# A change to a kernel

A Trainium2 kernel in raw Bass. Each change is traced through the code before it is run; then its result is given, and at the end why.

## The inputs

From the reference program:

~~~python
kernel_name = 'mk_decoder_postln_d2_seqx_r4_fa11b4'
~~~

The reference program's inputs, by name, type and shape:

~~~text
x: float32 [16, 256, 256]
ctx_512: float32 [16, 120, 128]
L0_attn_splat_centers: float32 [16, 16, 16]
L0_attn_splat_deltas: float32 [16, 16, 16]
L0_attn_splat_log_scales: float32 [16, 16]
L0_attn_splat_log_amplitudes: float32 [16, 16]
L0_attn_movement_scale: float32 []
L0_attn_temperature: float32 []
L0_attn_qkv_w: float32 [768, 256]
L0_attn_out_w: float32 [256, 256]
L0_xattn_Wq: float32 [256, 256]
L0_xattn_Wkv: float32 [512, 128]
L0_xattn_Wo: float32 [256, 256]
L0_ffn_router_w: float32 [256, 8]
L0_ffn_router_b: float32 [8]
L0_ffn_expert_w: float32 [8, 256, 256]
L0_ffn_expert_b: float32 [8, 256]
L1_attn_w_qkv: float32 [256, 768]
L1_attn_b_qkv: float32 [768]
L1_attn_w_out: float32 [256, 256]
L1_attn_b_out: float32 [256]
L1_xattn_ln1_g: float32 [256]
L1_xattn_ln1_b: float32 [256]
L1_xattn_ln2_g: float32 [256]
L1_xattn_ln2_b: float32 [256]
L1_xattn_a1_wq: float32 [16, 256, 32]
L1_xattn_a1_wk: float32 [16, 256, 32]
L1_xattn_a1_wv: float32 [16, 256, 32]
L1_xattn_a1_li1_w: float32 [512, 256]
L1_xattn_a1_li1_b: float32 [256]
L1_xattn_a1_lnx_g: float32 [256]
L1_xattn_a1_lnx_b: float32 [256]
L1_xattn_a1_lny_g: float32 [256]
L1_xattn_a1_lny_b: float32 [256]
L1_xattn_a1_ln3_g: float32 [256]
L1_xattn_a1_ln3_b: float32 [256]
L1_xattn_a1_li2_w: float32 [256, 1024]
L1_xattn_a1_li2_b: float32 [1024]
L1_xattn_a1_li3_w: float32 [1024, 256]
L1_xattn_a1_li3_b: float32 [256]
L1_xattn_a2_wq: float32 [16, 256, 32]
L1_xattn_a2_wk: float32 [16, 128, 32]
L1_xattn_a2_wv: float32 [16, 128, 32]
L1_xattn_a2_li1_w: float32 [512, 256]
L1_xattn_a2_li1_b: float32 [256]
L1_xattn_a2_lnx_g: float32 [256]
L1_xattn_a2_lnx_b: float32 [256]
L1_xattn_a2_lny_g: float32 [128]
L1_xattn_a2_lny_b: float32 [128]
L1_xattn_a2_ln3_g: float32 [256]
L1_xattn_a2_ln3_b: float32 [256]
L1_xattn_a2_li2_w: float32 [256, 1024]
L1_xattn_a2_li2_b: float32 [1024]
L1_xattn_a2_li3_w: float32 [1024, 256]
L1_xattn_a2_li3_b: float32 [256]
L1_ffn_expert_sel: float32 [16, 256]
L1_ffn_keys: float32 [16, 256, 64]
L1_ffn_values: float32 [16, 64, 256]
L1_ffn_route_scale: float32 [1]
~~~

## The kernel

This version passes the check below. Parts that the changes do not touch are left out, as marked.

~~~python
from contextlib import ExitStack
import concourse.bass as bass
from concourse import mybir
F32 = mybir.dt.float32
F16 = mybir.dt.float16
BF16 = mybir.dt.bfloat16
ALU = mybir.AluOpType
ACT = mybir.ActivationFunctionType
AX = mybir.AxisListType
P = 128
BATCH, TOK, DM, CTX_TOK, CTX_DIM = 16, 256, 256, 120, 128
LANES = 3
SETS = 2
HEADS = 16
NT = TOK // P
KT = DM // P
EPS = 1e-5
EXPERTS, TOP_EXPERTS, TOP_DIM, TOP_K = 8, 16, 64, 4
HID = 1024
NEG = -1.0e30
LOW, MARK = -3.0e38, 3.0e38
RING = 3
PBUF = 4
PBUF32 = 2
MBUF = 4
# ... lines 26 to 32 stand in the diff
EXACT_LAG = 2
PV_LAG = 4
class Attn:
    def __init__(self, name, dim, keys, scale, causal=False, keep_after=False, splat=False):
        self.name, self.dim, self.keys, self.scale = name, dim, keys, scale
        self.causal, self.keep_after, self.splat = causal, keep_after, splat
        self.tiles = HEADS * dim // P
# ... lines 40 to 53 left out
class Counts:
    def __init__(self):
        self.increments, self.awaited = {}, {}
    def one(self, sem):
        self.increments[sem.num] = self.increments.get(sem.num, 0) + 1
        return 1
    def sent(self, sem):
        return self.increments.get(sem.num, 0)
    def upcoming(self, engine, sem, n=1):
        key = (str(engine.engine), sem.num)
        self.awaited[key] = self.awaited.get(key, 0) + n
        return self.awaited[key]
# ... lines 66 to 73 left out
def phase_order():
    phases, at, started = [], {}, 0
    for lane in LANE_ORDER:
        k, b = at.get(lane, (len(ATTNS), None))
# ... lines 78 to 80 left out
        at[lane] = k + 1, b
    return phases
LANE = {b: lane for _, b, lane in phase_order()}
PHASES = [(k, b) for k, b, _ in phase_order()]
PHASE = {kb: p for p, kb in enumerate(PHASES)}
NEXT = {b: min((n for n in LANE if n > b and LANE[n] == LANE[b]), default=None) for b in LANE}
ORDER = [(k, b, h) for k, b in PHASES for h in heads_of(ATTNS[k])]
STEPS = len(ORDER) + PV_LAG
TAIL = len(ATTNS)
def low_on_pool(g):
    return g % PAIR == 1 and not ATTNS[ORDER[g][0]].keep_after
def ends_group(a, h):
    return h % a.group == a.group - 1 or h == HEADS - 1
CHAINS = [(k, b) for k in range(TAIL + 1) for b in range(BATCH)]
TURNS = 4
TURNS_OF_PHASE = HEADS // PAIR * TURNS
# ... lines 97 to 112 left out
def places(k, b):
    if k > 0:
        first = PHASE[k - 1, b] + 1
        for stage, at in EARLY[k]:
            yield stage, first * TURNS_OF_PHASE + at
    last = PHASE[k, b] - 1 if k < TAIL else first + 1
    late = LATE_SOON[k] if k > 0 and last == first else LATE.get(k, LATE_OTHER)
    for stage, at in late:
        yield stage, last * TURNS_OF_PHASE + at
PLACE = {(chain, stage): at for chain in CHAINS for stage, at in places(*chain)}
FIRST_CHAIN = (0, PHASES[0][1])
def has_stage(engine, stage):
    if stage in VECTOR_ONLY:
        return engine == "vector"
    return stage != "ctx" or engine in ("vector", "gpsimd")
def timetable(engine):
    table = {}
    for (chain, stage), at in sorted(PLACE.items(), key=lambda item: (item[1], item[0][0][0])):
        if chain != FIRST_CHAIN and has_stage(engine, stage):
            table.setdefault(at, []).append(chain)
    return table
TIMETABLE = {engine: timetable(engine) for engine in ENGINES}
def turn(engine, between, n, m):
    for chain in TIMETABLE[engine].get(n // PAIR * TURNS + m, ()):
        next(between[chain])
def finish(engine, between):
    for at in sorted(TIMETABLE[engine]):
        if at >= STEPS // PAIR * TURNS:
            for chain in TIMETABLE[engine][at]:
                next(between[chain])
def z_of(k, b):
    return (PHASE[k - 1, b] + 1) % 2
def decoder(nc, io, out):
    with ExitStack() as ctx:
        def sb(name, shape, dt=F32):
            return ctx.enter_context(nc.sbuf_tensor(name, shape, dt))
        def semaphore(name):
            return ctx.enter_context(nc.semaphore(name))
        def pair(name, tiles, n, partitions=P):
            return sb(name, [partitions, 2, tiles, n], F16)
        w_qkv0 = pair("w_qkv0", KT, 3 * DM)
# ... lines 154 to 158 left out
        w_exp = pair("w_exp", EXPERTS * KT, DM)
# ... lines 160 to 186 left out
        ident_h = sb("ident_h", [P, P], F16)
# ... lines 188 to 199 left out
        x = [sb(f"x{s}", [P, NT, DM]) for s in range(LANES)]
        xa = [sb(f"xa{s}", [P, NT, DM]) for s in range(LANES)]
        z = [sb(f"z{s}", [P, NT, DM]) for s in range(2)]
        cx = [sb(f"cx{s}", [P, CTX_DIM]) for s in range(LANES)]
        cxT = [t[:, 0:CTX_TOK] for t in cx]
# ... lines 205 to 216 left out
        xT, yT, xoT = inT[:, :, 0:KT, :], inT[:, :, KT:2 * KT, :], oT[:, :, 0:KT, :]
# ... lines 218 to 243 left out
        staged = [semaphore(f"staged{b}") for b in range(STAGING)]
        high_made = semaphore("high_made")
        low_made = semaphore("low_made")
        s_const = semaphore("s_const")
        a_full, v_full, o_full = semaphore("a_full"), semaphore("v_full"), semaphore("o_full")
        a_done, v_done, o_done = semaphore("a_done"), semaphore("v_done"), semaphore("o_done")
        x_in = [semaphore(f"x{s}_in") for s in range(LANES)]
        c_in = [semaphore(f"c{s}_in") for s in range(LANES)]
# ... lines 252 to 257 left out
        z_ready = [semaphore(f"z_ready{s}") for s in range(LANES)]
# ... lines 259 to 268 left out
        out_done = [semaphore(f"out{s}_done") for s in range(2)]
        counts = Counts()
        one, sent, upcoming, bank_of = counts.one, counts.sent, counts.upcoming, counts.bank_of
        def load(e, i, dst, src):
            e.dma_start(dst, src).then_inc(w_ready[i], 16)
            w_count[i] += 16
        def rows(ap, kt):
# ... lines 276 to 286 stand in the diff
            step_t, step_n = max(1, 512 // n), min(n, 512)
            for t in range(0, tiles, step_t):
                nt = min(step_t, tiles - t)
# ... lines 290 to 295 stand in the diff
        for n in range(EXPERTS):
            add_weight(w_exp, io["expert_w"][n], n * KT)
        for w, name in ((w_qkv2, "qkv2"), (w_o2, "o2")):
            add_weight(w, io[name])
        for a in range(2):
            for w, name in ((w_aq, f"wq{a}"), (w_ak, f"wk{a}"), (w_av, f"wv{a}"), (w_li1, f"li1_{a}"),
                            (w_li2, f"li2_{a}"), (w_li3, f"li3_{a}")):
# ... lines 303 to 311 stand in the diff
                load(e, 0, dlt[:, 1], io["deltas_t"].rearrange("(t p) d -> p t d", p=P))
                load(e, 0, s_small[:, 0:2], io["log_scales"])
                load(e, 0, s_small[:, 2:4], io["log_amps"])
                load(e, 0, s_small[:, 4:5], spread_row(io["movement"]))
                load(e, 0, s_small[:, 5:6], spread_row(io["temperature"]))
                load(e, 0, p32[0:EXPERTS, 1, 0:DM], io["expert_b"])
                load(e, 1, r_router[:, :], spread_row(io["router_b"]))
                load(e, 1, bq2[:, :], io["bqkv2"])
                for r, name in enumerate(("bo2", "li1_b0", "li1_b1", "li3_b0", "li3_b1")):
                    load(e, 0, p32[BROW + r:BROW + r + 1, 0, 0:DM], io[name].rearrange("(a n) -> a n", a=1))
                load(e, 1, r_route[:, :], spread_row(io["route"]))
                for a in range(2):
                    for dst, src in ((gx, "lnx_g"), (bx, "lnx_b"), (gy, "lny_g"), (by, "lny_b"),
                                     (g3, "ln3_g"), (b3, "ln3_b"), (b_li2, "li2_b")):
                        load(e, 1, dst[a][:, :], io[f"{src}{a}"])
# ... lines 327 to 336 stand in the diff
            def _(e):
                g = nc.gpsimd
                made = [0]
                def step(instruction):
                    made[0] += 1
                    instruction.then_inc(s_const, 1)
                    e.wait_ge(s_const, made[0])
                for t in (ident, ident_h, mask_k, mask_q):
# ... lines 345 to 347 left out
                for t in (ident, ident_h):
# ... lines 349 to 372 left out
                step(g.memset(pv[:, :, :], -1.0))
                step(g.memset(gm[:, :, :], 0.0))
            n_const = len("ident ident_h mask_k mask_q".split()) + 4 + 2 + 6
            s_act = semaphore("s_act")
            s_dv = semaphore("s_dv")
            @block.scalar
            def _(e):
# ... lines 380 to 389 stand in the diff
                made = [0]
                def step(instruction):
                    made[0] += 1
                    instruction.then_inc(s_dv, 1)
                    e.wait_ge(s_dv, made[0])
                e.wait_ge(s_const, n_const)
                e.wait_ge(w_ready[0], w_count[0])
# ... lines 397 to 399 left out
                step(v.tensor_tensor(s_small[:, 6:8], s_small[:, 6:8], s_small[:, 6:8], ALU.mult))
                step(v.tensor_scalar(s_small[:, 6:8], s_small[:, 6:8], 1e-8, None, ALU.add))
                step(v.reciprocal(s_small[:, 6:8], s_small[:, 6:8]))
                step(v.tensor_scalar(inv_var[:, :], s_small[:, 6:8], -0.5, None, ALU.mult))
                step(v.tensor_scalar(s_small[:, 10:11], s_small[:, 10:11], 1.0, None, ALU.add))
                step(v.reciprocal(s_small[:, 10:11], s_small[:, 10:11]))
                step(v.tensor_scalar(dlt[:, :, :, :], dlt[:, :, :, :], s_small[:, 10:11], 0.2, ALU.mult, ALU.mult))
                step(v.tensor_tensor(cen[:, :, :, :], cen[:, :, :, :], dlt[:, :, :, :], ALU.add))
                step(v.tensor_tensor(dlt[:, 0], cen[:, 0], cen[:, 0], ALU.mult))
                step(v.tensor_reduce(w_bias[:, :], dlt[:, 0], AX.X, ALU.add))
                step(v.tensor_tensor(w_bias[:, :], w_bias[:, :], inv_var[:, :], ALU.mult))
                step(v.tensor_scalar(s_small[:, 5:6], s_small[:, 5:6], 0.1, 10.0, ALU.max, ALU.min))
                step(v.reciprocal(s_small[:, 5:6], s_small[:, 5:6]))
                step(v.tensor_scalar(s_small[:, 8:10], s_small[:, 8:10], s_small[:, 5:6], None, ALU.mult))
                for o in range(2):
                    step(v.tensor_reduce(parity[:, o:o + 1], block16[:, o::2, 0], AX.X, ALU.add))
                    step(v.tensor_scalar(k_scale[:, o], s_small[:, 8:10], parity[:, o:o + 1], None, ALU.mult))
                step(v.tensor_scalar(cen[:, 1], cen[:, 1], -2.0, None, ALU.mult))
                for t in range(KT):
                    step(v.tensor_tensor(minus2c[:, t].rearrange("p (h s) -> p h s", s=16), block16[:, :, :],
                                         cen[:, 1, t:t + 1, :].broadcast_to([P, 8, 16]), ALU.mult))
                step(v.tensor_scalar(b_rows[:, 0, :], p32[BROW:BROW + 5, 0, 0:DM], W_SCALE, None, ALU.mult))
                step(v.scalar_tensor_tensor(b_rows[:, 1, :], p32[BROW:BROW + 5, 0, 0:DM], W_SCALE, b_rows[:, 0, :],
                                            ALU.mult, ALU.subtract))
                step(v.tensor_scalar(g_rows[:, 0, :], p32[GROW:GROW + 2, 0, :], W_SCALE, None, ALU.mult))
                step(v.scalar_tensor_tensor(g_rows[:, 1, :], p32[GROW:GROW + 2, 0, :], W_SCALE, g_rows[:, 0, :],
                                            ALU.mult, ALU.subtract))
# ... lines 427 to 437 stand in the diff
                return freed[what]
            def was_split(*what):
                return ready[what]
            def has_high(*what):
                return high.get(what, freed[what])
            def low_made_of(g):
                on_pool = low_on_pool(g)
                return pp_ready if on_pool else ps_ready, sum(low_on_pool(m) == on_pool for m in range(g + 1))
            def loads_of(b):
                return sum(LANE[n] == LANE[b] for n in range(b + 1))
# ... lines 448 to 450 left out
            def _(e):
                mm = nc.tensor.matmul
# ... lines 453 to 471 left out
                def product_of_banks(o, stationary, moving, halves, start):
                    for half, split_half in enumerate(halves):
                        if split_half is not None:
                            e.wait_ge(*was_split(*split_half))
                        for n in (2 * half, 2 * half + 1):
                            for a_, b_ in PARTS:
                                last = mm(o, stationary(a_, n), moving(b_, n), start=start and (n, a_, b_) == (0, 0, 0),
                                          stop=half == 1 and n == 3 and (a_, b_) == PARTS[-1])
                    return last
                def product(o, stationary, moving, n_in, more=False, start=True, low=None, x_moves=True):
                    highs = [(n, a_, b_) for n in range(n_in) for a_, b_ in ((0, 0), (1, 0) if x_moves else (0, 1))]
                    lows = [(n, 0, 1) if x_moves else (n, 1, 0) for n in range(n_in)]
                    for n, a_, b_ in highs:
                        mm(o, stationary(a_, n), moving(b_, n), start=start and (n, a_, b_) == (0, 0, 0), stop=False)
                    if low is not None:
                        e.wait_ge(*was_split(*low))
                    for n, a_, b_ in lows:
                        last = mm(o, stationary(a_, n), moving(b_, n), start=False, stop=n == n_in - 1 and not more)
# ... lines 490 to 496 stand in the diff
                    if after is not None:
                        stream(ps, meanwhile)
                        e.wait_ge(*after)
                    for f in range(n_feat):
                        for t in range(NT):
                            c = (first + f) * P
                            last = nc.tensor.transpose(ps[:, f * TOK + t * P:f * TOK + t * P + P],
                                                       src[:, t, c:c + P], ident[:, :])
                    last.then_inc(a_full, one(a_full))
                def to_xT(src, normed, *what, by="dve"):
                    if by == "act":
# ... lines 508 to 514 stand in the diff
                            ready[(*what, 0)] = ready[what]
                            times["split"] += 1
                            ready[what] = ready[(*what, 2)] = split_done, times["split"]
                    for m in range(0, tiles, 2):
                        ps = slot("a", *what, by=by)
                        freed[(*what, m)] = freed[what]
                        for i in range(2):
                            c = col + (m + i) * P
                            last = product(ps[:, i * TOK:i * TOK + n_tok],
                                           lambda wp, n: ws[:, wp, n, c:c + P],
                                           lambda xp, n: src[:, xp, n, 0:n_tok], n_in,
# ... lines 526 to 531 stand in the diff
                        if bias is not None:
                            for part in range(2):
                                mm(o, ident_h[BROW:BROW + 5, BROW + bias:BROW + bias + 1].broadcast_to([5, n]), b_rows[:, part, :],
                                   start=part == 0, stop=False)
                        if halves is not None:
                            last = product_of_banks(o, lambda xp, m: src[:, xp, m, t0:t0 + n],
                                                    lambda wp, m: ws[:, wp, k0 + m, col:col + cols],
                                                    halves if i == 0 else (None, None), bias is None)
                            continue
                        last = product(o, lambda xp, m: src[:, xp, m, t0:t0 + n],
                                       lambda wp, m: ws[:, wp, k0 + m, col:col + cols], n_in,
                                       start=bias is None, low=low if i == 0 else None, x_moves=False)
# ... lines 544 to 546 left out
                def values(a, ws, col, src, n_in, *what):
                    if a.dim == 16:
                        token_major(ws, col, 256, src, n_in, a.key_tiles, "a", *what, by="dve")
                    else:
                        for tile in a.key_tiles:
                            token_major(ws, col, 512, src, n_in, [tile], "a", *what, by="dve")
                def row_scores(pair):
# ... lines 554 to 560 left out
                    for i in range(NT):
                        n = P if a.causal and i == 0 else a.keys
                        for g, ps in zip(pair, banks):
                            t, q0, kx = a.at(ORDER[g][2])
                            last = mm(ps[:, i * TOK:i * TOK + n], qT[s][q0:q0 + 32, 0, t, i * P:i * P + P],
# ... lines 566 to 568 left out
                    if a.causal:
                        for ps in banks:
                            for c in (0, P):
                                mm(ps[:, c:c + P], ident_h[:, :], mask_q[:, c:c + P], start=False, stop=False)
                            mm(ps[:, TOK + P:2 * TOK], ident_h[:, :], mask_q[:, 0:P], start=False, stop=True
                               ).then_inc(v_full, one(v_full))
                def exact_scores(pair):
                    k, b, _ = ORDER[pair[0]]
                    a, s = ATTNS[k], PHASE[k, b] % SETS
                    banks = [slot("a", "p", g) for g in pair]
                    e.wait_ge(*moved("max", pair[-1]))
                    for j, (k0, n) in enumerate(a.key_tiles):
                        i0 = j * P if a.causal else 0
                        for kp, qp in PARTS:
                            for g, ps in zip(pair, banks):
                                t, q0, kx = a.at(ORDER[g][2])
                                mm(ps[0:n, j * TOK:j * TOK + TOK - i0], kT[s][q0:q0 + 32, kp, kx, k0:k0 + n],
# ... lines 586 to 588 left out
                    for g, ps in zip(pair, banks):
                        h = ORDER[g][2]
                        rows = ps[0:n, :].rearrange("p (j c) -> p j c", j=NT)
                        if a.causal:
                            blocks = rows[:, :, 0:P]
                            mm(blocks, ident_h[:, :], mask_k[:, :].rearrange("p (a n) -> p a n", a=1
                                                                             ).broadcast_to([P, NT, P]),
                               start=False, stop=False)
                        for i in range(NT):
# ... lines 598 to 602 left out
                            moving = ident_h[:, :]
# ... lines 604 to 607 left out
                            last = mm(o, negm[:, h * NT + i:h * NT + i + 1].broadcast_to([P, n]), moving,
                                      start=False, stop=i == NT - 1)
                        last.then_inc(a_full, one(a_full))
                def weighted_values(g):
# ... lines 612 to 624 left out
                    for i in range(NT):
                        c = i * TOK + (h % a.group) * (D + 1)
                        o = o_bank[group % 2][:, c:c + D + 1]
                        if a.keep_after:
                            for part in range(2):
                                mm(o, pr(part, P, i * P), zero_one[:, :], start=part == 0, stop=False)
                            if i == 0:
                                for pp, vp in PARTS:
                                    mm(o, pr(pp, P, TOK), val[s][:, vp, HEADS + h, :], start=False, stop=False)
                            else:
                                for part in range(2):
                                    mm(o, pr(part, P, TOK + P), zero_one[:, :], start=False, stop=False)
                            for pp, vp in PARTS:
                                last = mm(o_bank[group % 2][:, c:c + D], probm[:, pp, g % MBUF, i, :],
# ... lines 639 to 642 left out
                        for j in js:
                            n = a.key_tiles[j][1]
                            c1 = j * TOK + i * P - (j * P if a.causal else 0)
                            for pp, vp in PARTS:
                                last = mm(o, pr(pp, n, c1), val[s][0:n, vp, j * HEADS + h, 32 - D:33],
# ... lines 648 to 652 left out
                def gates_transposed(chosen, k, b):
# ... lines 654 to 656 left out
                    for part in range(2):
                        for t in range(NT):
                            c = part * TOK + t * P
                            last = mm(ps[0:16, c:c + P], gm_parts[:, part, t, :], ident_h[:, :],
                                      start=True, stop=True)
                    last.then_inc(a_full, one(a_full))
                def gain_rows(i):
                    ps = slot("v", "gain")
                    for part in range(2):
                        last = mm(ps[:, :], ident_h[GROW:GROW + 2, GROW + i:GROW + i + 1].broadcast_to([2, P]),
                                  g_rows[:, part, :], start=part == 0, stop=part == 1)
                    last.then_inc(v_full, one(v_full))
                def hidden_layer(w1, w2, name, k, b, xT, hidT, bias=None, gates=None, low=None):
                    for part in range(2):
# ... lines 671 to 675 left out
                        if gates is not None:
                            for m in range(part * 4, part * 4 + 4, 2):
                                ps = slot("v", "mix")
                                for i in range(2):
                                    for p_ in range(2):
                                        last = mm(ps[:, i * TOK:(i + 1) * TOK], gates[:, m + i, :], gmT[:, p_, :],
# ... lines 682 to 689 left out
                def between_attentions(k, b):
# ... lines 691 to 710 left out
                    if k == 2:
# ... lines 712 to 717 left out
                        for n in range(EXPERTS):
                            if n in (1, 4):
                                yield
                            if n == 1:
                                e.wait_ge(*moved("gmT", k, b))
# ... lines 723 to 740 left out
                    if k == 5:
# ... lines 742 to 748 left out
                        e.wait_ge(*moved("gmT", k, b))
# ... lines 750 to 752 left out
                    if k == 0:
                        e.wait_ge(x_in[s], 16 * loads_of(b))
# ... lines 755 to 811 left out
            def _(e):
# ... lines 813 to 826 left out
                def to_features(ps, high, at, gain=None, offset=None):
# ... lines 828 to 831 left out
                    for f in range(KT):
                        for dst in (high[:, 0, f, :], raw[:, at + f, :]):
                            last = act(dst, src[:, f, :], ACT.Identity, bias=offset[:, f:f + 1],
                                       scale=1.0 if gain is None else gain[:, f:f + 1])
# ... lines 836 to 862 left out
                def value_tiles(a, s):
                    cols = HEADS * a.dim
# ... lines 865 to 869 left out
                def exponentials(g):
# ... lines 871 to 876 left out
                    cols = TOK * len(a.key_tiles) - (P if a.causal else 0)
                    act(p32[0:n, g % PBUF32, 0:cols], ps[0:n, 0:cols], ACT.Exp, bias=p_log[0:n, :], scale=a.scale)
                    act(prob[0:n, 0, g % PBUF, 0:cols], ps[0:n, 0:cols], ACT.Exp, bias=p_log[0:n, :],
                        scale=a.scale).then_inc(a_done, one(a_done))
                def hidden_layer(k, name, function, bias=None):
                    for part in range(2):
                        at = next_half()
                        for m in range(0, 4, 2):
                            e.wait_ge(a_full, upcoming(e, a_full))
                            ps = ring_a[bank_of(e, a_full)]
                            if bias is None:
                                last = act(raw[:, at + m:at + m + 2, :], ps[:, :].rearrange("p (t n) -> p t n", t=2),
                                           function, scale=1 / W_SCALE)
# ... lines 890 to 897 left out
                def between_attentions(k, b):
# ... lines 899 to 914 left out
                    if k == 2:
# ... lines 916 to 924 left out
                        act(gmT[:, :, :], ring_a[bank_of(e, a_full)][0:16, :].rearrange("p (c n) -> p c n", c=2),
                            ACT.Copy).then_inc(a_done, one(a_done))
# ... lines 927 to 936 left out
                    if k == 5:
# ... lines 938 to 940 left out
                        act(ex[:, :, :], ring_a[bank_of(e, a_full)][:, 0:NT * TOP_EXPERTS].rearrange(
                            "p (t n) -> p t n", t=NT), ACT.Exp, scale=-1 / W_SCALE).then_inc(a_done, one(a_done))
                        yield
                        e.wait_ge(a_full, upcoming(e, a_full))
                        act(gmT[:, :, :], ring_a[bank_of(e, a_full)][0:16, :].rearrange("p (c n) -> p c n", c=2),
                            ACT.Copy).then_inc(a_done, one(a_done))
# ... lines 947 to 952 left out
                    else:
# ... lines 954 to 961 left out
                        if i == 1:
                            e.wait_ge(a_full, upcoming(e, a_full))
                            ps = ring_a[bank_of(e, a_full)]
                            for dst in (yT[:, 0, 0, 0:CTX_TOK], raw[:, at + 2, 0:CTX_TOK]):
                                last = act(dst, ps[:, 0:CTX_TOK], ACT.Identity, bias=by[i][:, 0:1],
                                           scale=gy[i][:, 0:1])
# ... lines 968 to 1009 left out
            def _(e):
# ... lines 1011 to 1027 left out
                def norm_end(number, src, dst, ready=dve_step, n=P, nt=NT):
                    i = (number - 1) % 2
                    e.wait_ge(rstd_ready, number)
                    for t in range(nt):
                        signal = dve_step if t < nt - 1 else ready
                        v.tensor_scalar(dst[0:n, t, :], src[0:n, t, :], mv[i][0:n, t, 0:1], rstd[i][0:n, t:t + 1],
                                        ALU.subtract, ALU.mult).then_inc(signal, one(signal))
                    e.wait_ge(dve_step, sent(dve_step))
                    e.wait_ge(ready, sent(ready))
                def gain(s):
                    e.wait_ge(v_full, upcoming(e, v_full))
                    rows = ring_v[bank_of(e, v_full)][:, :].rearrange("p (c a n) -> p c a n", c=2, a=1)
                    for c, op, done in ((0, ALU.mult, dve_step), (1, ALU.add, v_done)):
                        v.scalar_tensor_tensor(xa[s][:, :, :], rows[:, c].broadcast_to([P, NT, DM]), 1 / W_SCALE,
                                               xa[s][:, :, :], ALU.mult, op).then_inc(done, one(done))
# ... lines 1043 to 1045 left out
                def split(src, high, low, scale=None):
# ... lines 1047 to 1050 left out
                    v.tensor_scalar(high, src, scale, None, ALU.mult).then_inc(dve_step, one(dve_step))
                    e.wait_ge(dve_step, sent(dve_step))
                    return v.scalar_tensor_tensor(low, src, scale, high, ALU.mult, ALU.subtract)
                def next_half(*what):
                    e.wait_ge(*moved(*what))
# ... lines 1056 to 1099 left out
                def split_values(a, k, b):
                    s = PHASE[k, b] % SETS
                    cols = HEADS * a.dim
# ... lines 1103 to 1117 left out
                def low_exponentials(g):
                    a = ATTNS[ORDER[g][0]]
                    e.wait_ge(*moved("p", g))
                    rows = a.key_tiles[0][1]
                    cols = TOK * len(a.key_tiles) - (P if a.causal else 0)
                    low_part(prob[0:rows, 1, g % PBUF, 0:cols], p32[0:rows, g % PBUF32, 0:cols],
                             prob[0:rows, 0, g % PBUF, 0:cols]).then_inc(ps_ready, one(ps_ready))
# ... lines 1125 to 1140 left out
                def add_bank(dst, other, scale=1 / W_SCALE):
                    e.wait_ge(v_full, upcoming(e, v_full))
                    ps = ring_v[bank_of(e, v_full)][:, :].rearrange("p (t n) -> p t n", t=NT)
                    v.scalar_tensor_tensor(dst[:, :, :], ps, scale, other[:, :, :],
                                           ALU.mult, ALU.add).then_inc(v_done, one(v_done))
                    e.wait_ge(v_done, sent(v_done))
                def hidden_layer(name, k, b, hidT, dst, gated=False):
                    for part in range(2):
# ... lines 1149 to 1152 left out
                        for m in (0, 2):
                            e.wait_ge(*moved(name + str(part), k, b, m))
                            tiles = raw[:, at + m:at + m + 2, :]
# ... lines 1156 to 1165 left out
                def choose_best():
                    e.wait_ge(v_full, upcoming(e, v_full))
                    v.scalar_tensor_tensor(
# ... lines 1169 to 1171 left out
                        ALU.mult, ALU.add).then_inc(v_done, one(v_done))
# ... lines 1173 to 1177 left out
                    v.tensor_scalar(nmax[:, :], top8[:, :, 0], -1.0, None, ALU.mult).then_inc(nmax_ready, one(nmax_ready))
# ... lines 1179 to 1186 left out
                    for t in range(NT):
                        v.tensor_scalar(gm[:, t, 0:EXPERTS], gm[:, t, 0:EXPERTS], gate[:, t:t + 1],
                                        None, ALU.mult).then_inc(dve_step, one(dve_step))
# ... lines 1190 to 1194 left out
                def choose_four(k, b):
                    e.wait_ge(*moved("sel", k, b))
# ... lines 1197 to 1212 left out
                    v.tensor_scalar(gate[:, :], gate[:, :], r_route[:, 0:1], None, ALU.mult).then_inc(dve_step, one(dve_step))
                    v.scalar_tensor_tensor(gm[:, :, :], mr[:, :, 0:16], 2.0, pe16[:, :, 0:16],
                                           ALU.is_equal, ALU.mult).then_inc(dve_step, one(dve_step))
# ... lines 1216 to 1225 left out
                def between_attentions(k, b):
# ... lines 1227 to 1264 left out
                    if k == 2:
# ... lines 1266 to 1269 left out
                        for n in range(EXPERTS):
# ... lines 1271 to 1276 left out
                            for t in range(NT):
                                signal = dve_step if t < NT - 1 else v_done
                                v.scalar_tensor_tensor(x[s][:, t, :], ps[:, t * DM:(t + 1) * DM],
                                                       gmw[:, t, n:n + 1], x[s][:, t, :],
                                                       ALU.mult, ALU.add).then_inc(signal, one(signal))
# ... lines 1282 to 1287 left out
                    if k == 4:
                        e.wait_ge(c_in[s], 16 * 2 * loads_of(b))
# ... lines 1290 to 1294 left out
                    if k >= 4:
# ... lines 1296 to 1300 left out
                        if k == 4:
                            number = norm_begin(xa[s])
                            yield
                            norm_end(number, xa[s], xa[s])
                            gain(s)
                            number = norm_begin(xa[s])
                            yield
                            norm_end(number, xa[s], zk, z_ready[s])
                            yield
                        else:
                            v.tensor_tensor(flat(zk), flat(x[s]), flat(xa[s]), ALU.add).then_inc(x_free, one(x_free))
# ... lines 1312 to 1332 left out
                    if k == 1:
                        e.wait_ge(c_in[s], 16 * (2 * loads_of(b) - 1))
                        split(cxT[s], yT[:, 0, 0, 0:CTX_TOK], yT[:, 1, 0, 0:CTX_TOK]
# ... lines 1336 to 1341 left out
                    else:
                        at = next_half("yT", k, b)
                        low_part(xT[:, 1], raw[:, at:at + KT, :], xT[:, 0]).then_inc(dve_step, one(dve_step))
                        low_part(yT[:, 1, 0, 0:CTX_TOK], raw[:, at + 2, 0:CTX_TOK], yT[:, 0, 0, 0:CTX_TOK]
                                 ).then_inc(split_done, one(split_done))
                    yield
                    for what in ("q", "k"):
                        if a.splat:
                            at = next_half(what + "_raw", k, b)
                            v.tensor_tensor(raw[:, at + KT:at + 2 * KT, :], raw[:, at:at + 2, :],
                                            raw[:, at:at + 2, :], ALU.mult).then_inc(split_done, one(split_done))
# ... lines 1353 to 1361 left out
                for _ in between[FIRST_CHAIN]:
                    pass
                for n in range(0, STEPS, PAIR):
# ... lines 1365 to 1379 left out
            def _(e):
# ... lines 1381 to 1386 left out
                def low_exponentials(m):
                    a = ATTNS[ORDER[m][0]]
                    e.wait_ge(*moved("p", m))
                    n = a.key_tiles[0][1]
                    cols = TOK * len(a.key_tiles) - (P if a.causal else 0)
                    g.tensor_tensor(prob[0:n, 1, m % PBUF, 0:cols], p32[0:n, m % PBUF32, 0:cols],
                                    prob[0:n, 0, m % PBUF, 0:cols], ALU.subtract).then_inc(pp_ready, one(pp_ready))
# ... lines 1394 to 1403 left out
                def between_attentions(k, b):
                    s = LANE[b]
                    if k > 0:
                        yield
                        root()
                        if k >= 4:
                            g.tensor_tensor(xa[s][:, :, :], xa[s][:, :, :], xs,
# ... lines 1411 to 1443 left out
                for _ in between[FIRST_CHAIN]:
                    pass
                for n in range(0, STEPS, PAIR):
                    turn("gpsimd", between, n, 0)
                    for head in (n - EXACT_LAG, n - EXACT_LAG + 1):
                        if 0 <= head < len(ORDER) and low_on_pool(head):
                            low_exponentials(head)
                        if 0 <= head < len(ORDER) and ATTNS[ORDER[head][0]].keep_after:
# ... lines 1452 to 1471 stand in the diff
                    fetch(cx[LANE[b]][0:CTX_TOK, :], io["ctx"][b], c_in[LANE[b]])
                def send(b):
# ... lines 1474 to 1484 stand in the diff
                        fetch_x(following, b)
                    if (k, stage) == (TAIL, "r3"):
                        send(b)
                    if (k, stage) == (1, "xT"):
                        fetch_ctx(b)
                    if (k, stage) == (4, "xT") and following is not None:
                        fetch_ctx_t(following, b)
                for s in range(2):
                    e.wait_ge(out_done[s], 16 * sum(z_of(TAIL, b) == s for b in range(BATCH)))
def laid_out(i):
# ... lines 1495 to 1500 left out
    d = {
        "x": np_("x"),
        "ctx": np_("ctx_512"),
        "ctx_t": np_("ctx_512").transpose(0, 2, 1),
# ... lines 1505 to 1530 left out
    for a in range(2):
        pre = f"L1_xattn_a{a + 1}_"
# ... lines 1533 to 1536 left out
        for w in ("li1", "li2", "li3"):
            d[f"{w}_{a}"] = np_(f"{pre}{w}_w")
# ... lines 1539 to 1545 left out
    return {k: np.ascontiguousarray(v) for k, v in d.items()}
def kernel(**inputs):
# ... lines 1548 to 1551 left out
    data = laid_out(inputs)
    arrays = {f"in_{name}": a for name, a in data.items()}
    io = {name: nc.dram_tensor(f"in_{name}", a.shape, _mybir.dt.from_np(a.dtype), kind="ExternalInput").ap()
          for name, a in data.items()}
    out = nc.dram_tensor("out_0", (BATCH, TOK, DM), _mybir.dt.float32, kind="ExternalOutput").ap()
    decoder(nc, io, out)
    r = _run(nc, [arrays], core_ids=[0])
    return r.results[0]["out_0"]
~~~

## The check

Each version is built for the chip and then run in the instruction-level simulator with its race detector on. The run must end, and the outputs must be finite and agree with the reference within bounds. A version can fail by a data race, a semaphore race, a deadlock, NaN or inf, wrong values, a read of memory that it has not written, or a refusal by the build. The simulator fills memory that was never written with NaN and refuses most reads of bytes that still belong to an earlier tile. The race detector takes semaphore waits and drains, with what follows from them, as order. Queue order serves between TensorE's matmuls and transposes, except in the row-tile case below; on another engine it does not order a compute instruction's write after an earlier compute instruction's read, whatever the distance. It also counts as data races, when nothing orders them, two engines on one PSUM bank and 32-partition quadrant, reads included; two matmuls from different row tiles of one tiling mode into one bank and quadrant; and two Pool instructions in which different Q7 cores both read or both write the same 16 partitions, the cores being counted from each operand's start partition. A wait on an engine's compute instruction covers its earlier compute instructions. Most reads of SBUF or PSUM bytes last written under another tensor's name are refused, padding included.

## Change 1, to the kernel above

~~~diff
--- before.py
+++ after.py
@@ -26,7 +26,8 @@
 W_SCALE = 64.0
 P_LOG = 4.1588830833596715
 PARTS = ((0, 0), (1, 0), (0, 1))
-STAGING = 8
+STAGING = 5
+AT_ONCE = 4
 PAIR = 2
 BROW, GROW = 32, 64
 STREAM_NORM, STREAM_GATES, STREAM_HEADS, STREAM_ROWS = 0, 0, 0, 2
@@ -276,11 +277,11 @@
             return ap.rearrange("(t p) n -> p t n", p=P) if kt > 1 else ap
         def spread_row(ap):
             return ap.rearrange("(a n) -> a n", a=1).broadcast_to([P, ap.shape[0]])
-        buffers = x + xa + z
+        buffers = xa + z
         def staging(n, tiles, cols):
             flat = buffers[n % STAGING][:, :, :].rearrange("p a b -> p (a b)")
             return flat[:, 0:tiles * cols].rearrange("p (a b) -> p a b", b=cols)
-        chunks = []
+        chunks, made_with = [], {}
         def add_weight(w, src, first=0):
             tiles, n = src.shape[0] // P, src.shape[1]
             view = src.rearrange("(t p) n -> p t n", p=P)
@@ -290,6 +291,7 @@
                 for c in range(0, n, step_n):
                     m = min(step_n, n - c)
                     chunks.append((w[:, :, first + t:first + t + nt, c:c + m], view[:, t:t + nt, c:c + m], nt, m))
+            made_with[w.name] = len(chunks)
         for w, name in ((w_qkv0, "qkv0"), (w_o0, "o0"), (w_q1, "q1"), (w_kv1, "kv1"), (w_o1, "o1"),
                         (w_router, "router")):
             add_weight(w, io[name])
@@ -303,9 +305,41 @@
                 add_weight(w[a], io[name])
         for w, name in ((w_sel, "sel"), (w_keys, "keys"), (w_vals, "values")):
             add_weight(w, io[name])
+        def fetch_weights(e, n):
+            _, src, tiles, cols = chunks[n]
+            if n >= STAGING:
+                e.wait_ge(low_made, n + 1 - STAGING)
+            e.dma_start(staging(n, tiles, cols), src).then_inc(staged[n % STAGING], 16)
+        def weights_high(e, n):
+            parts, _, tiles, cols = chunks[n]
+            e.wait_ge(staged[n % STAGING], 16 * (n // STAGING + 1))
+            nc.scalar.activation(parts[:, 0], staging(n, tiles, cols), ACT.Copy, scale=W_SCALE
+                                 ).then_inc(high_made, 1)
+        def weights_on_pool(e, n):
+            parts, _, tiles, cols = chunks[n]
+            e.wait_ge(staged[n % STAGING], 16 * (n // STAGING + 1))
+            nc.gpsimd.tensor_scalar(parts[:, 0], staging(n, tiles, cols), W_SCALE, None, ALU.mult)
+            nc.gpsimd.tensor_scalar(staging(n, tiles, cols), staging(n, tiles, cols), W_SCALE, None, ALU.mult
+                                    ).then_inc(high_made, 1)
+            e.wait_ge(high_made, n + 1)
+            nc.gpsimd.tensor_tensor(parts[:, 1], staging(n, tiles, cols), parts[:, 0], ALU.subtract
+                                    ).then_inc(low_made, 1)
+        def weights_low(e, n):
+            parts, _, tiles, cols = chunks[n]
+            e.wait_ge(staged[n % STAGING], 16 * (n // STAGING + 1))
+            e.wait_ge(high_made, n + 1)
+            nc.vector.scalar_tensor_tensor(parts[:, 1], staging(n, tiles, cols), W_SCALE, parts[:, 0],
+                                           ALU.mult, ALU.subtract).then_inc(low_made, 1)
+        def rows_of(t, b):
+            return t[b].rearrange("(t p) f -> p t f", p=P)
+        def later_chunk(step):
+            n = AT_ONCE + step // PAIR
+            return range(n, min(n + 1, len(chunks)))
         with nc.Block() as block:
             @block.sync
             def _(e):
+                for n in range(AT_ONCE):
+                    fetch_weights(e, n)
                 load(e, 0, cen[:, 0], io["centers"].rearrange("(t p) d -> p t d", p=P))
                 load(e, 0, cen[:, 1], io["centers_t"].rearrange("(t p) d -> p t d", p=P))
                 load(e, 0, dlt[:, 0], io["deltas"].rearrange("(t p) d -> p t d", p=P))
@@ -327,10 +361,10 @@
                     for c, name in enumerate(("ln_g", "ln_b")):
                         load(e, 0, p32[GROW + a:GROW + a + 1, 0, c * DM:(c + 1) * DM],
                              io[f"{name}{a}"].rearrange("(a n) -> a n", a=1))
-                for n, (_, src, tiles, cols) in enumerate(chunks):
-                    if n >= STAGING:
-                        e.wait_ge(low_made, n + 1 - STAGING)
-                    e.dma_start(staging(n, tiles, cols), src).then_inc(staged[n % STAGING], 16)
+                for b in range(LANES):
+                    e.dma_start(x[LANE[b]][:, :, :], rows_of(io["x"], b)).then_inc(x_in[LANE[b]], 16)
+                for b in range(LANES):
+                    e.dma_start(cxT[LANE[b]], io["ctx_t"][b]).then_inc(c_in[LANE[b]], 16)
                 e.wait_ge(w_ready[0], w_count[0])
                 e.wait_ge(w_ready[1], w_count[1])
             @block.gpsimd
@@ -380,10 +414,8 @@
                 e.wait_ge(w_ready[0], w_count[0])
                 nc.scalar.activation(s_small[:, 6:10], s_small[:, 0:4], ACT.Exp).then_inc(s_act, 1)
                 nc.scalar.activation(s_small[:, 10:11], s_small[:, 4:5], ACT.Exp, scale=-1.0).then_inc(s_act, 1)
-                for n, (parts, _, tiles, cols) in enumerate(chunks):
-                    e.wait_ge(staged[n % STAGING], 16 * (n // STAGING + 1))
-                    nc.scalar.activation(parts[:, 0], staging(n, tiles, cols), ACT.Copy, scale=W_SCALE
-                                         ).then_inc(high_made, 1)
+                for n in range(AT_ONCE):
+                    weights_high(e, n)
             @block.vector
             def _(e):
                 v = nc.vector
@@ -427,11 +459,8 @@
                 step(v.tensor_scalar(b_exp[:, 0, :], p32[0:EXPERTS, 1, 0:DM], W_SCALE, None, ALU.mult))
                 step(v.scalar_tensor_tensor(b_exp[:, 1, :], p32[0:EXPERTS, 1, 0:DM], W_SCALE, b_exp[:, 0, :],
                                             ALU.mult, ALU.subtract))
-                for n, (parts, _, tiles, cols) in enumerate(chunks):
-                    e.wait_ge(staged[n % STAGING], 16 * (n // STAGING + 1))
-                    e.wait_ge(high_made, n + 1)
-                    v.scalar_tensor_tensor(parts[:, 1], staging(n, tiles, cols), W_SCALE, parts[:, 0],
-                                           ALU.mult, ALU.subtract).then_inc(low_made, 1)
+                for n in range(AT_ONCE):
+                    weights_low(e, n)
         with nc.Block() as block:
             freed, ready, raw_order, low_banks, high = {}, {}, [], [], {}
             def moved(*what):
@@ -490,7 +519,7 @@
                     return last
                 def stream(ps, times):
                     for _ in range(times):
-                        mm(ps[:, :], ident_h[:, :], w_exp[:, 0, 0:2, :].rearrange("p t n -> p (t n)"),
+                        mm(ps[:, :], ident_h[:, :], w_qkv0[:, 0, 0, 0:512],
                            start=True, stop=True)
                 def transposes(src, n_feat, *what, first=0, by="dve", after=None, meanwhile=0):
                     ps = slot("a", *what, by=by)
@@ -508,7 +537,13 @@
                         to_raw(*what)
                     after = None if normed is None else (normed, upcoming(e, normed))
                     transposes(src, KT, *what, by=by, after=after, meanwhile=STREAM_NORM)
+                waited = [AT_ONCE]
+                def weights_made(ws):
+                    if made_with.get(ws.name, 0) > waited[0]:
+                        waited[0] = made_with[ws.name]
+                        e.wait_ge(low_made, waited[0])
                 def feature_major(ws, col, tiles, src, n_in, n_tok, *what, by="act", low=None):
+                    weights_made(ws)
                     if by == "act":
                         to_raw(*what)
                         if tiles == 4:
@@ -526,6 +561,7 @@
                                            low=low if (m, i) == (0, 0) else None)
                         last.then_inc(a_full, one(a_full))
                 def token_major(ws, col, cols, src, n_in, tiles, which, *what, k0=0, bias=None, by="act", low=None, halves=None):
+                    weights_made(ws)
                     ps = slot(which, *what, by=by)
                     for i, (t0, n) in enumerate(tiles):
                         o = ps[0:n, i * cols:(i + 1) * cols]
@@ -1452,20 +1488,18 @@
                             masked_exponentials(head)
                     for m in range(1, TURNS):
                         turn("gpsimd", between, n, m)
+                    for w in later_chunk(n):
+                        weights_on_pool(e, w)
                 finish("gpsimd", between)
             @block.sync
             def _(e):
                 def fetch(dst, src, sem):
                     e.dma_start(dst, src).then_inc(sem, 16)
-                def rows_of(t, b):
-                    return t[b].rearrange("(t p) f -> p t f", p=P)
-                def fetch_x(b, last=None):
-                    if last is not None:
-                        e.wait_ge(*moved("x", last))
+                def fetch_x(b, last):
+                    e.wait_ge(*moved("x", last))
                     fetch(x[LANE[b]][:, :, :], rows_of(io["x"], b), x_in[LANE[b]])
-                def fetch_ctx_t(b, last=None):
-                    if last is not None:
-                        e.wait_ge(*moved("yT", 4, last))
+                def fetch_ctx_t(b, last):
+                    e.wait_ge(*moved("yT", 4, last))
                     fetch(cxT[LANE[b]], io["ctx_t"][b], c_in[LANE[b]])
                 def fetch_ctx(b):
                     e.wait_ge(*was_split("xT", 1, b))
@@ -1474,11 +1508,11 @@
                     e.wait_ge(*moved("out", b))
                     s = z_of(TAIL, b)
                     e.dma_start(rows_of(out, b), z[s][:, :, :]).then_inc(out_done[s], 16)
-                for b in range(LANES):
-                    fetch_x(b)
-                for b in range(LANES):
-                    fetch_ctx_t(b)
-                for (chain, stage), _ in sorted(PLACE.items(), key=lambda item: item[1]):
+                fetched = AT_ONCE
+                for (chain, stage), at in sorted(PLACE.items(), key=lambda item: item[1]):
+                    while fetched < len(chunks) and (fetched - STAGING - AT_ONCE + 1) * TURNS <= at:
+                        fetch_weights(e, fetched)
+                        fetched += 1
                     k, b = chain
                     following = NEXT[b]
                     if (k, stage) == (TAIL, "h2") and following is not None:
~~~

### Trace

1. Hunks in order.
- Constants: `STAGING` 8 to 5, `AT_ONCE = 4`.
- `buffers` drops `x` and becomes `xa + z`, five tensors. `made_with` records a chunk count for each weight name.
- New helpers: `fetch_weights`, `weights_high`, `weights_on_pool`, `weights_low`, `later_chunk`; `rows_of` moves up from the second sync block. They touch `staged`, `high_made`, `low_made`, `staging(n)` and `parts`.
- First block: sync fetches four chunks, then the small loads, then `x` and `cxT` for three lanes. ScalarE and VectorE convert four chunks.
- PE: `stream` reads `w_qkv0`, and `weights_made` waits on `low_made`.
- Pool loop: one `weights_on_pool` per pair step.
- Second sync block: `fetch_x` and `fetch_ctx_t` lose their unconditional form, and weight fetches are woven into the places.

2. Staging slots. `buffers` has 3 + 2 = 5 entries, matching `STAGING = 5`. Each holds NT*DM = 512 fp32 per partition. `step_t, step_n = max(1, 512 // n), min(n, 512)` bounds a chunk at 512 values: n=768 gives 1x512 and 1x256, n=256 gives 2x256. The view fits.

3. Do the first four chunks cover what the first chain needs? `w_qkv0` has two tiles of 768 columns, so four chunks (0 to 3) and `made_with` = 4. Sync fills slots 0 to 3, ScalarE raises `high_made` to 4, and VectorE raises `low_made` to 4. The `with nc.Block()` boundary separates this from the second block. `weights_made(w_qkv0)` tests 4 > 4 and adds no wait, as it should.

4. Does `stream` read unwritten bytes? It now reads `w_qkv0[:, 0, 0, 0:512]`, the high part of tile 0, columns 0 to 511. Chunk 0 wrote exactly that range under the same name. The constants STREAM_NORM and STREAM_GATES are 0 anyway.

5. First-block activation loads. `x[...]` is no longer staging, so its early DMA meets no weight chunk. Each `x_in[LANE[b]]` gets 16 for its first load, which is what `16 * loads_of(b)` expects. `c_in` also gets 16, the first of the values that `2 * loads_of(b) - 1` expects. The removed unconditional fetches are replaced one for one.

6. Slot reuse by DMA. Chunk 4 uses slot 4, and `n >= STAGING` is false: slot 4 is untouched by staging. Chunk 5 uses slot 0 and waits `low_made >= 1`. Chunk 9 uses slot 4 and waits for 5, which is chunk 4 finished on Pool. A middle one, chunk 20, uses slot 0 and waits for 16, which chunk 15 supplies. The per-slot `staged` targets are 16*(n//5+1): chunk 5 needs 32 on slot 0, and its fetch follows chunk 0's full consumption, so two fetches never share a partial count.

7. Do the semaphore producers change safely? `high_made` and `low_made` come from ScalarE and VectorE up to 4, then only from Pool. The block boundary lies between. For chunk 4 Pool raises `high_made` to 5 and waits for `n + 1` = 5. Counts agree.

8. Could the woven order deadlock? `later_chunk(0)` is chunk 4 and `later_chunk(2)` is chunk 5, so chunk n falls at the end of pair n-4, near turn 4(n-4). Its fetch is issued at the first place with `at >= (n-8)*4`. Chunk 8 is eligible at 0 and consumed around turn 16 to 19. Sync's only blocking waits before a fetch belong to earlier places, or to `low_made >= n-4`, which Pool supplies at pair n-9. The lead is about sixteen turns. PE's `made_with` for the experts is reached near chunk 16, pair 12. No cycle appears in the printed lines, though many place tables are left out.

9. Operand legality on Pool. `weights_on_pool` reads and writes SBUF only: fp32 staging, fp16 parts. Nothing touches PSUM, and the scalar is an immediate. The memory spaces are legal by the Trainium skill's "GPSIMD Engine Reference", which bars only PSUM here.

10. Now the three Pool instructions, one at a time, for chunk 4 in slot 4 (`z[1]`).
- A: `nc.gpsimd.tensor_scalar(parts[:, 0], staging(n, tiles, cols), W_SCALE, ...)` reads `z[1]`, writes the high part, and carries no increment.
- B: `nc.gpsimd.tensor_scalar(staging(n, tiles, cols), staging(n, tiles, cols), W_SCALE, ...).then_inc(high_made, 1)` reads and writes `z[1]`.
- `e.wait_ge(high_made, n + 1)`, i.e. 5.
- C: `tensor_tensor(parts[:, 1], staging, parts[:, 0], SUBTRACT)`.

C reads what A and B wrote. The wait on B covers the earlier A, so C is ordered.

11. What orders B's write of `z[1]` after A's read of the same bytes? The preceding wait on `staged[4]` precedes both, and `high_made` is waited only after B. A has no `then_inc`, and no drain or wait stands between A and B. The check's rule states that queue order off TensorE does not order a write after an earlier read, whatever the distance. The Trainium skill's "GPSIMD Engine Reference" likewise says consecutive Pool instructions are no barrier between the Q7 cores, completion gating only those who wait on the semaphore. Here both operands start at partition 0, so each core meets only its own partitions; that limits actual damage to values but supplies no semaphore or drain. The pair is an unordered write after read over the whole chunk. It repeats for chunk 5 in `xa[0]`, for a middle chunk 20 in `xa[0]`, and for the last chunk, on every schedule.

12. Are `xa` and `z` free during the decoder loop? The fetch waits only for `low_made`, never for a main-loop reader. The printed uses include `norm_end(..., xa[s], zk, z_ready[s])` at `k == 4` and the add into `zk` beyond it; some uses at smaller k are left out. The chunk count is also partly hidden. If chunks end before the first user, this is clean. It stays a second possible race of the same kind, undecided by the printed lines.

13. Weighing. Slot counts, first-chain coverage, activation counts and the handover of semaphores close. Values would be right if A ran to its end before B: `64*x` then minus its fp16 high part. The certain fault is step 11: B overwrites staging that A reads, with only Pool queue order between them, met at the first pair step. Step 12 could only add another data race. The forecast is a data-race report in `weights_on_pool`.

Verdict before the run: it fails with a data race (chance of passing: 13 in 100).

### Result

The version passed the check. It also gave the right result on a Trainium2 chip.

## Why change 1 passed

A near version read memory that it had not written, or went out of bounds:

~~~text
RuntimeError: Attempt to read data for sbuf tensor w_exp (id: 12) accessed memory that's uninitialized
~~~

From that version to this one:

~~~diff
--- before.py
+++ after.py
@@ -520,5 +520,5 @@
                 def stream(ps, times):
                     for _ in range(times):
-                        mm(ps[:, :], ident_h[:, :], w_exp[:, 0, 0:2, :].rearrange("p t n -> p (t n)"),
+                        mm(ps[:, :], ident_h[:, :], w_qkv0[:, 0, 0, 0:512],
                            start=True, stop=True)
                 def transposes(src, n_feat, *what, first=0, by="dve", after=None, meanwhile=0):
~~~

The easiest place to break is the warm-up matmul in `stream`, because this change moves most weight conversion out of the first block. Only `range(AT_ONCE)`, four chunks, is converted there. For `w_qkv0` these are two tiles times column pieces of 512 and 256, so exactly four chunks.

`w_exp` is added after six other weights, so its chunks are made later by `weights_on_pool`. `stream` never calls `weights_made`, so nothing makes it wait for them. It now reads `w_qkv0[:, 0, 0, 0:512]`, which is chunk 0's high part, written before the block boundary under the same name.

The near version differs only in reading `w_exp[:, 0, 0:2, :]` there, and the simulator reported `w_exp` as uninitialized. The message names no instruction; an early `stream` call is likely, since `STREAM_ROWS` is 2. Before the change the same read was safe, because all chunks were converted in the first block. The deciding rule, no read of unwritten memory, is the check's and the message's. The near version on a chip: not run.

The printed consumers `feature_major` and `token_major` are guarded by `e.wait_ge(low_made, waited[0])` in `weights_made`, and slot reuse by `e.wait_ge(low_made, n + 1 - STAGING)`.

The trace in hindsight. Step 11 went wrong. It treated the first `tensor_scalar`, reading `staging(n, tiles, cols)`, followed by the in-place one as a certain race. On the chip its own citation speaks against harm, though it is no order by the check's rule: the GPSIMD page says a core starts the next instruction only after finishing its share of this one. Both operands start at partition 0 with the same shape, so the core that reads the bytes is the one that overwrites them. By the check's sentence that queue order does not order a write after an earlier read, the pair is unordered, and yet it was not reported. The run does not show why the detector accepted the pair.

Step 13 rests its forecast on that same pair. Step 4 is right that chunk 0 wrote the bytes that `stream` reads, but its closing remark on two zero constants overlooks `STREAM_ROWS` = 2, and it never asks about the old `w_exp` operand. Step 8's "near chunk 16" has no printed count behind it. Step 12's possible race on `xa` and `z` was not reported in the passing version.

To carry over. When weight preparation moves from a preamble into the main loop, check every reader of each weight, warm-up matmuls included, for a wait or an earlier block that makes those bytes. For two Pool instructions on the same partitions from the same start, that one core both reads and writes the bytes is no order in the check: look for a wait or an explicit drain between them, and do not take a pass for one.
